# Two pre-norm layers of causal attention and feed-forward gating, sixteen batches

A Trainium2 kernel in raw Bass, and a series of changes to it. Each change is traced through the code, then its result is given.

Each batch is computed as a first half (layer norm, multi-query scores with a null key, a gated feed-forward) and a second half (normalisation, layer 1 attention, output), each a list of named steps with weights. `merged` interleaves the first half of one batch with the second half of the batch before it, so 16 batches take 17 trips, and the sync queue, ScalarE, VectorE and TensorE each walk the same list `trip.steps` in their own instruction stream. TensorE fills eight PSUM banks that `bank_plan` assigns from pools, in rotation within a pool. ScalarE and VectorE drain them, GpSimd takes small operations and the sync queue moves data. Order between engines comes from the counting semaphores `filled`, `drained` and the named ones, while several SBUF buffers are shared under two names and rely on the order of steps in the list.

## The inputs

The reference program's inputs, by name, type and shape:

~~~text
L0_attn_x: float32 [16, 512, 128]
L0_attn_Wq: float32 [128, 1024]
L0_attn_Wkv: float32 [128, 64]
L0_attn_null_kv: float32 [64]
L0_attn_Wout: float32 [1024, 128]
L0_ffn_w_gate: int32 [384, 128]
L0_ffn_w_up: int32 [384, 128]
L0_ffn_w_down: int32 [128, 384]
L1_attn_W_qkv: float32 [128, 384]
L1_attn_b_qkv: float32 [384]
L1_attn_W_proj: float32 [128, 128]
L1_attn_b_proj: float32 [128]
L1_ffn_Win: float32 [128, 64]
L1_ffn_bin_: float32 [64]
L1_ffn_W1: float32 [64, 16]
L1_ffn_b1: float32 [64, 16]
L1_ffn_W2: float32 [64, 16]
L1_ffn_b2: float32 [64]
L1_ffn_Wout: float32 [64, 128]
L1_ffn_bout: float32 [128]
~~~

## The kernel

This version passes the check below. Parts that the changes do not touch are left out, as marked.

~~~python
from contextlib import ExitStack
import numpy as np
import concourse.bass as bass
from concourse import mybir
F32 = mybir.dt.float32
F32R = mybir.dt.float32r
BF16 = mybir.dt.bfloat16
I32 = mybir.dt.int32
ALU = mybir.AluOpType
ACT = mybir.ActivationFunctionType
P = 128
B, T, D = 16, 512, 128
NB = T // P
H = 16
NG = 4
GH = H // NG
D0 = 64
D1 = D // H
HID = 384
NHID = HID // P
M1, IN1 = 64, 16
NE = M1 * IN1 // P
EPS = 1e-5
CHAIN = (10, 15)
RING = 6
NEG = -1e30
DEQ = 1.0 / 127.0
RES = {}
_at = 0
for _name, _n in [("ident", P), ("wkv", P), ("vs", P), ("maskq", T), ("maskk", P), ("onehot", NG * 32), ("lowmask", 3),
                  ("bqk", 2 * NG), ("bqk_low", 2 * NG), ("wv", P), ("bv", P), ("wp", P), ("bp", P), ("win", P),
                  ("bin", 1), ("w1", NE), ("b1", NE), ("w2", NE * 32), ("b2", 1), ("wo1", P), ("bout", P)]:
    RES[_name] = (_at, _at + _n)
    _at += _n
NRES = _at
STG = {"wq": (0, 2048), "qk": (2048, 3072), "sel": (3072, 4096), "exp": (4096, 5120)}
NSTG = 5120
ST2 = {"nullsel": (0, 1024), "null": (1024, 1088)}
NST2 = 1088
KOFF = (0, 512, 1024, 896)
def kw(kb):
    return T - P * kb
def units(layer, *heads):
    return [((kind, layer, h, u), 0.6) for u in range(3) for kind, h in heads]
def first_half():
    s = [(("ln", 0), 2), (("xt", 0), 3), (("kv",), 2), (("vs",), 2), (("prep0", 0), 2), (("prep0", 1), 2), (("prep0", 2), 2)]
    s += units(0, ("sm", 0)) + [(("prep0", 3), 2), (("gate", 0), 1), (("up", 0), 1)]
    s += units(0, ("sm", 1)) + [(("gate", 1), 1), (("up", 1), 1)]
    s += units(0, ("sm", 2)) + [(("gate", 2), 1), (("up", 2), 1)] + units(0, ("sm", 3))
    s += [(("max", 0, 0), 1), (("down",), 3), (("mt", 0, 0), 1), (("prep0", 4), 1)]
    for g in range(NG):
        h, more = GH * g, g + 1 < NG
        s += units(0, ("st", h), ("sm", h + 4)) if more else units(0, ("st", h))
        if more:
            s += [(("prep0", h + 5), 1)]
        s += units(0, ("st", h + 1), ("sm", h + 5)) if more else units(0, ("st", h + 1))
        if more:
            s += [(("prep0", h + 6), 1)]
        s += [(("av0", h // 2), 2.5)]
        s += units(0, ("st", h + 2), ("sm", h + 6)) if more else units(0, ("st", h + 2))
        if more:
            s += [(("prep0", h + 7), 1)]
        s += units(0, ("st", h + 3), ("sm", h + 7)) if more else units(0, ("st", h + 3))
        if more:
            s += [(("max", 0, g + 1), 0.5)]
        s += [(("av0", h // 2 + 1), 2.5)]
        if more:
            s += [(("mt", 0, g + 1), 0.5)]
            if g + 2 < NG:
                s += [(("prep0", h + 8), 1)]
        s += [(("den", g), 2.5)]
    return s + [(("denc",), 1)]
def second_half():
    s = [(("lt",), 3), (("rt",), 2)] + [(("norm", p), 1) for p in range(H // 2)] + [(("out0",), 9), (("ln", 1), 4), (("xt", 1), 3)]
    s += [(("prep1", 0), 3), (("v1",), 2), (("s1",), 2), (("ex", 0), 1), (("ex", 1), 1)] + units(1, ("sm", 0))
    s += [(("ex", 2), 1), (("ex", 3), 1)] + units(1, ("sm", 1)) + [(("con", 0), 1), (("ex", 4), 1), (("ex", 5), 1)]
    s += units(1, ("sm", 2)) + [(("ex", 6), 1), (("ex", 7), 1)] + units(1, ("sm", 3))
    s += [(("max", 1, 0), 1), (("con", 1), 1), (("mt", 1, 0), 1), (("prep1", 1), 2), (("ffo",), 2)]
    for g in range(NG):
        h, more = GH * g, g + 1 < NG
        for j in range(GH):
            s += units(1, ("st", h + j), ("sm", h + GH + j)) if more else units(1, ("st", h + j))
        if more:
            s += [(("max", 1, g + 1), 1)]
        s += [(("av1", g), 3)]
        if more:
            s += [(("mt", 1, g + 1), 1)]
        if g + 2 < NG:
            s += [(("prep1", g + 2), 2)]
    return s + [(("tr", n), 1) for n in range(NB)] + [(("att",), 2), (("proj",), 2)]
def merged(first, second, until=0.97):
    at, t = [], 0
    total = sum(w for _, w in first)
    for stp, w in first:
        at.append((t, 0, len(at), stp))
        t += w
    t, k = 0, until * total / sum(w for _, w in second)
    for stp, w in second:
        at.append((t * k, 1, len(at), stp))
        t += w
    order = [stp for *_, stp in sorted(at)]
    for one, other in ((("lt",), ("gate", 0)), (("out0",), ("down",)), (("down",), ("ex", 0)), (("vs",), ("xt", 1)),
                       (("xt", 0), ("ln", 1)), (("lt",), ("max", 0, 0)), (("proj",), ("denc",))):
        assert order.index(one) < order.index(other), (one, other)
    return order
def bank_plan(steps):
    uses, order = [0] * 8, {}
    turns = {"st": 0, "sm": 0, "any": 0}
    def take(name, pool):
        if pool == "st":
            bank = turns[pool] % 3
        elif pool == "sm":
            bank = 3 + turns[pool] % 2
        elif pool == "any":
            bank = 5 + turns[pool] % 2
        else:
            bank = 7
        if pool in turns:
            turns[pool] += 1
        order[name] = (bank, uses[bank])
        uses[bank] += 1
    for st in steps:
        kind = st[0]
        if kind in ("st", "sm"):
            take(st, kind)
        elif kind == "prep1":
            take(("prep1", "q", st[1]), "any")
            take(("prep1", "k", st[1]), "any")
        elif kind == "den":
            if st[1] == 0:
                take(("den",), "sums")
        elif kind not in ("ln", "max", "denc"):
            take(st, "any")
    return order, uses
class Trip:
    def __init__(self, steps, full, banks, bank_filled, bank_drained):
        self.steps = steps
        self.unit, self.uses = bank_plan(steps)
        self.full, self.banks, self.bank_filled, self.bank_drained = full, banks, bank_filled, bank_drained
        self.missing = [0] * 8
    def _before(self, i, b):
        return 0 if isinstance(i, int) and i == 0 else i * self.full[b] - self.missing[b]
    def _plan(self, name):
        return self.unit[name[0] if isinstance(name[0], tuple) else name]
    def has(self, *name):
        return name in self.unit
    def bank(self, *name):
        return self.banks[self._plan(name)[0]]
    def filled(self, *name):
        return self.bank_filled[self._plan(name)[0]]
    def drained(self, *name):
        return self.bank_drained[self._plan(name)[0]]
    def nth(self, i, *name):
        b, k = self._plan(name)
        return self._before(i, b) + (k + 1)
    def after(self, i, *name):
        b, k = self._plan(name)
        return self._before(i, b) + (k + 2)
    def distinct(self, own, *names):
        last = {}
        for name in names:
            b, k = self.unit[name]
            if b != (self.unit[own][0] if own else None) and k >= self.unit[last.get(b, name)][1]:
                last[b] = name
        return last.values()
    def earlier(self, i, b):
        return self._before(i, b) + 1
def two_layers(nc, x_d, res_d, stg_d, st2_d, wout_d, wg_d, wu_d, wd_d, out_d):
    with ExitStack() as ctx:
        def sb(name, shape, dt=F32):
            return ctx.enter_context(nc.sbuf_tensor(name, shape, dt))
        def sem(name):
            return ctx.enter_context(nc.semaphore(name))
# ... lines 174 to 189 left out
        k_lead, k_rest = sb("k_lead", [P, T], F32R), sb("k_rest", [P, T], F32R)
        v0, s_null = sb("v0", [P, NB, D0]), sb("s_null", [P, H, NB])
        cut, cut1 = sb("cut", [P, 2, T], F32R), sb("cut1", [P, T], F32R)
        q_two, q_max = sb("q_two", [P, RING, T], F32R), sb("q_max", [P, RING, T], F32R)
# ... lines 194 to 205 left out
        rt_r, rt_f = cut1, k1_st[:].bitcast(F32)
        gated0, f1 = sb("gated0", [P, T]), sb("f1", [P, T])
        hg, hidden, pieces = f1, o1[:, 0:NHID], o1
        th = att_t = den_s
        s_parts, att = cut1[:], xn[:].rearrange("p n (h d) -> p n h d", h=H)
        g1 = xf
        rec1 = sb("rec1", [P, 2, H])
        masked = sb("masked", [P, 2, T], BF16)
        banks = [ctx.enter_context(nc.psum_tensor(f"bank{n}", [P, T], F32)) for n in range(8)]
        stage = probs[0][:].rearrange("p h c -> p (h c)")
        stage2 = o0[:].rearrange("p h c -> p (h c)")
        stage_i = o1[:].rearrange("p h c -> p (h c)").bitcast(I32)
        def R(name):
            return res[:, RES[name][0]:RES[name][1]]
        ident = R("ident")
        counts = {}
        def counting(name, per, half=0, step=1, base=0):
            s = sem(name)
            counts[s.name] = per, half, step, base
            return s
        def count(i, s, n):
            per, half, step, base = counts[s.name]
            return i * (per * step) + (n + base - half * per) * step
# ... lines 229 to 265 left out
        def _(sp):
# ... lines 267 to 277 left out
            def trip_sp(i, trip):
                bank, filled, drained, nth, after, earlier = trip.bank, trip.filled, trip.drained, trip.nth, trip.after, trip.earlier
                for stp in trip.steps:
# ... lines 281 to 289 left out
                    elif kind == "prep0" and stp[1] % 2 == 1:
                        h = stp[1] - 1
                        r = h % RING
                        sp.wait_ge(drained("prep0", h + 1), after(i, "prep0", h + 1))
                        sp.sem_inc(passed, 1)
                        if h >= RING:
                            sp.wait_ge(drained("st", 0, h + 1 - RING, 2), after(i, "st", 0, h + 1 - RING, 2))
                            sp.sem_inc(passed, 1)
                        sp.dma_start(q_max[0:D0, r:r + 2, :].bitcast(F32), q_two[0:D0, r:r + 2, :].bitcast(F32)).then_inc(q_top, 16)
                    elif kind == "mt":
                        layer, g = stp[1:]
# ... lines 301 to 303 left out
                        if layer == 0:
                            for e in range(2):
                                r = (GH * g + 2 * e) % RING
                                sp.dma_start(q_max[D0:D0 + 2, r:r + 2, :].bitcast(F32), src[16 * e:16 * e + 16]).then_inc(q_rows, 16)
                        else:
                            for j in range(GH):
# ... lines 310 to 332 left out
        def _(pool):
# ... lines 334 to 343 left out
            pool.wait_ge(setup_g, 6)
            nc.gpsimd.memset(k_rest[D0:D0 + 2, :].bitcast(F32), -1.0).then_inc(setup_g, 1)
            pool.wait_ge(setup_g, 7)
            nc.gpsimd.memset(ones, 1.0).then_inc(setup_g, 1)
            pool.wait_ge(setup_g, 8)
            def rstd_of(i, layer):
                pool.wait_ge(var_made[layer], count(i, var_made[layer], 1))
                nc.gpsimd.tensor_tensor(rstd[:], var_e[:], half_neg[:], ALU.pow).then_inc(rstd_made[layer], 1)
# ... lines 352 to 358 left out
        def _(act):
            def copy(out, in_):
                return nc.scalar.activation(out, in_, ACT.Copy)
            act.wait_ge(loads, 16 * 7)
            act.wait_ge(setup_v, 1)
            act.wait_ge(setup_g, 8)
            def trip_act(i, trip):
                bank, filled, drained, nth, after, earlier = trip.bank, trip.filled, trip.drained, trip.nth, trip.after, trip.earlier
                for stp in trip.steps:
# ... lines 368 to 377 left out
                    elif kind == "prep0":
# ... lines 379 to 381 left out
                        if h >= 2:
                            act.wait_ge(drained("prep0", h - 2), after(i, "prep0", h - 2))
                        nc.scalar.activation(cut[:, cut_at[stp], :], ps[:], ACT.Copy,
                                             scale=R("lowmask")[:, 0:1]).then_inc(lead_made[0], 1)
                    elif kind == "prep1":
                        g = stp[1]
                        for n, which in enumerate("qk"):
# ... lines 389 to 394 left out
                            nc.scalar.activation(cut1[:], ps[:], ACT.Identity,
                                                                scale=R("lowmask")[:, 1 + n:2 + n],
                                                                bias=R("bqk_low")[:, NG * n + g:NG * n + g + 1]).then_inc(lead_made[1], 1)
                    elif kind == "mt":
                        layer, g = stp[1:]
                        act.wait_ge(filled(stp), nth(i, stp))
                        ps = bank(stp)
                        copy(max_t[layer][:, g % 2, :], ps[0:2 * GH * NB, 0:P]).then_inc(drained(stp), 1)
                        if layer == 0:
                            if g == 0 and trip.has("lt"):
                                act.wait_ge(rt_made, count(i, rt_made, 1))
                            act.wait_ge(p_arg_made, count(i, p_arg_made, g + 1))
                            nc.scalar.activation(p_null[:, GH * g:GH * g + GH, :], p_arg[:, GH * g:GH * g + GH, :],
                                                                  ACT.Exp, scale=D0 ** -0.5).then_inc(p_null_made, 1)
                    elif kind == "st":
                        layer, h, u = stp[1:]
                        scale = float(D0 if layer == 0 else D1) ** -0.5
                        if layer == 0 and u == 0 and not (trip is trips[0] and h < GH):
                            act.wait_ge(probs_used, count(i, probs_used, h // GH))
# ... lines 414 to 419 left out
                        nc.scalar.activation(pr[:, a:b], ps[:, 0:b - a], ACT.Exp, scale=scale).then_inc(drained(stp), 1)
                    elif kind == "gate":
                        act.wait_ge(filled(stp), nth(i, stp))
                        ps = bank(stp)
                        if stp[1] >= 1:
                            act.wait_ge(drained("gate", stp[1] - 1), after(i, "gate", stp[1] - 1))
                        nc.scalar.activation(th[:], ps[:], ACT.Tanh, scale=0.5).then_inc(th_made[0], 1)
                    elif kind == "down":
                        act.wait_ge(filled(stp), nth(i, stp))
                        ps = bank(stp)
                        nc.scalar.activation(th[:], ps[:], ACT.Tanh, scale=0.5).then_inc(th_made[0], 1)
                    elif kind == "av0":
                        act.wait_ge(filled(stp), nth(i, stp))
                        ps = bank(stp)
                        copy(o0[:, stp[1], :], ps[:]).then_inc(drained(stp), 1)
                    elif kind == "denc":
                        if trip.has("proj"):
                            act.wait_ge(out_made, count(i, out_made, 1))
                        act.wait_ge(filled("den"), nth(i, "den"))
# ... lines 439 to 445 left out
                    elif kind == "s1":
                        act.wait_ge(filled(stp), nth(i, stp))
                        ps = bank(stp)
                        nc.scalar.activation(s_parts, ps[:], ACT.Identity, bias=R("bin")).then_inc(lead_made[1], 1)
                    elif kind == "ex":
                        n = stp[1]
                        act.wait_ge(filled(stp), nth(i, stp))
# ... lines 453 to 468 left out
                        act.wait_ge(filled(stp), nth(i, stp))
                        ps = bank(stp)
                        copy(att_t[:], ps[:]).then_inc(drained(stp), 1)
            trip_act(0, trips[0])
            with act.Fori(1, B) as i:
                trip_act(i, trips[1])
            trip_act(B, trips[2])
        @block.vector
        def _(dve):
            v = nc.vector
            dve.wait_ge(loads, 16 * 7)
            n = 0
            def setup(ins):
                nonlocal n
                n += 1
                ins.then_inc(setup_b, 1)
                dve.wait_ge(setup_b, n)
            def stg(name):
                return stage[:, STG[name][0]:STG[name][1]]
            def cut_weights(lead, rest, full):
                setup(v.tensor_copy(lead, full))
                setup(v.tensor_tensor(rest, full, lead.bitcast(F32), ALU.subtract))
            cut_weights(wq_lead[:].rearrange("p h n -> p (h n)"), wq_rest[:].rearrange("p h n -> p (h n)"), stg("wq"))
            cut_weights(qk_lead[:].rearrange("p a g n -> p (a g n)"), qk_rest[:].rearrange("p a g n -> p (a g n)"), stg("qk"))
            setup(v.tensor_copy(sel[:].rearrange("p h n -> p (h n)"), stg("sel")))
            setup(v.tensor_copy(spread[:].rearrange("p h n -> p (h n)"), stg("exp")))
            setup(v.tensor_copy(ident_b[:], ident))
            setup(v.tensor_copy(maskk_b[:], R("maskk")))
            null_row = stage2[:, ST2["null"][0]:ST2["null"][1]]
            for h in range(H):
                setup(v.tensor_tensor(gated0[:, 0:D0], stg("wq")[:, P * h:P * h + D0], null_row, ALU.mult))
                setup(v.tensor_reduce(R("vs")[:, D0 + h:D0 + h + 1], gated0[:, 0:D0], mybir.AxisListType.X, ALU.add))
            deq = stage[:, 0:3 * HID]
            setup(v.tensor_copy(deq, stage_i[:, 0:3 * HID]))
            setup(v.tensor_scalar(deq, deq, DEQ, None, ALU.mult))
            cut_weights(wgu_lead[:].rearrange("p a c n -> p (a c n)"), wgu_rest[:].rearrange("p a c n -> p (a c n)"), deq[:, 0:2 * HID])
            setup(v.tensor_scalar(wdown[:].rearrange("p c n -> p (c n)"), deq[:, 2 * HID:3 * HID], 0.5, None, ALU.mult))
            dve.wait_ge(setup_p, 1)
            setup(v.tensor_copy(null_out[:], banks[0][:, 0:P]))
            v.tensor_copy(gated0[:, 0:1], ident[:, 0:1]).then_inc(setup_v, 1)
            def trip_dve(i, trip):
                bank, filled, drained, nth, after, earlier = trip.bank, trip.filled, trip.drained, trip.nth, trip.after, trip.earlier
                chained = [iter(range(1, n + 1)) for n in CHAIN]
                def layer_norm(src, layer):
                    for n in range(NB):
                        last = v.bn_stats(stats[:, n, :], src[:, n, :])
                    last.then_inc(dve_chain[layer], 1)
                    dve.wait_ge(dve_chain[layer], count(i, dve_chain[layer], next(chained[layer])))
                    dve.sem_inc(passed, 1)
                    for n in range(NB):
                        last = v.bn_aggr(mv[:, n, :], stats[:, n, :])
                    last.then_inc(dve_chain[layer], 1)
                    dve.wait_ge(dve_chain[layer], count(i, dve_chain[layer], next(chained[layer])))
                    v.tensor_scalar(var_e[:], mv[:, :, 1], EPS, None, ALU.add).then_inc(var_made[layer], 1)
                    dve.wait_ge(rstd_made[layer], count(i, rstd_made[layer], 1))
                    for n in range(NB):
                        last = v.tensor_scalar(xn[:, n, :], src[:, n, :], mv[:, n, 0:1], rstd[:, n:n + 1], ALU.subtract, ALU.mult)
                    last.then_inc(xn_made[layer], 1)
                for stp in trip.steps:
                    kind = stp[0]
                    if kind == "ln":
                        if stp[1] == 0:
                            dve.wait_ge(x_loaded, count(i, x_loaded, 1))
                        other = ("xt", 1 - stp[1])
                        if trip.has(*other) and trip.steps.index(other) < trip.steps.index(stp):
                            dve.wait_ge(filled(other), nth(i, other))
                        layer_norm((x_t, x1_t)[stp[1]], stp[1])
                    elif kind == "xt":
                        dve.wait_ge(lead_made[stp[1]], count(i, lead_made[stp[1]], lead_of[stp]))
                        ps = bank(stp)
                        v.tensor_tensor(x_rest[stp[1]][:], ps[:], x_lead[stp[1]][:].bitcast(F32), ALU.subtract).then_inc(drained(stp), 1)
                    elif kind == "kv":
                        dve.wait_ge(lead_made[0], count(i, lead_made[0], lead_of[stp]))
                        ps = bank(stp)
                        v.tensor_tensor(k_rest[0:D0, :], ps[0:D0, :], k_lead[0:D0, :].bitcast(F32), ALU.subtract).then_inc(drained(stp), 1)
                    elif kind == "vs":
                        dve.wait_ge(filled(stp), nth(i, stp))
                        ps = bank(stp)[:].rearrange("p (n c) -> p n c", n=NB)
                        v.tensor_copy(v0[:], ps[:, :, 0:D0])
                        v.tensor_copy(s_null[:].rearrange("p h n -> p n h"), ps[:, :, D0:D0 + H]).then_inc(drained(stp), 1)
                    elif kind == "prep0":
                        h = stp[1]
                        dve.wait_ge(lead_made[0], count(i, lead_made[0], lead_of[stp]))
                        ps = bank(stp)
                        if h >= RING:
                            dve.wait_ge(drained("st", 0, h - RING, 2), after(i, "st", 0, h - RING, 2))
                            dve.wait_ge(q_top, count(i, q_top, (h - RING) // 2 + 1))
                        v.tensor_tensor(q_two[:, h % RING, :], ps[:], cut[:, cut_at[stp], :].bitcast(F32), ALU.subtract).then_inc(drained(stp), 1)
                    elif kind == "prep1":
                        g = stp[1]
                        if g >= 2:
                            dve.wait_ge(drained("st", 1, GH * (g - 2) + 3, 2), after(i, "st", 1, GH * (g - 2) + 3, 2))
                        for n, (which, dst) in enumerate((("q", q1_st[:, g % 2, :]), ("k", k1_st[:]))):
                            dve.wait_ge(lead_made[1], count(i, lead_made[1], lead_of[stp] - 1 + n))
                            if g >= 1 and n == 1:
                                dve.wait_ge(k1_spread, count(i, k1_spread, GH * g))
                            v.scalar_tensor_tensor(dst, bank("prep1", which, g)[:], R("bqk")[:, NG * n + g:NG * n + g + 1],
                                                   cut1[:].bitcast(F32), ALU.add, ALU.subtract).then_inc(drained("prep1", which, g), 1)
                    elif kind == "sm":
                        layer, h, u = stp[1:]
                        dve.wait_ge(filled(stp), nth(i, stp))
                        ps = bank(stp)
                        out = masked[:, trip.unit[stp][0] - 3]
                        dve.sem_inc(passed, 1)
                        for qb in ((3,), (2, 0), (1,))[u]:
                            w, at = P * (qb + 1), (384 if qb == 0 else 0)
                            last = v.tensor_tensor_reduce(out[:, at:at + w], ps[:, at:at + w], R("maskq")[:, T - w:T], 1.0, -3e38,
                                                          ALU.add, ALU.max, rowmax[layer][:, h % GH, qb:qb + 1])
                        last.then_inc(drained(stp), 1)
                    elif kind == "max":
                        layer, g = stp[1:]
                        dve.wait_ge(drained("sm", layer, GH * g + 3, 2), after(i, "sm", layer, GH * g + 3, 2))
                        if layer == 0:
                            sn = s_null[:, GH * g:GH * g + GH, :]
                            v.tensor_tensor(rowmax[layer][:], rowmax[layer][:], sn, ALU.max).then_inc(dve_chain[layer], 1)
                            dve.wait_ge(dve_chain[layer], count(i, dve_chain[layer], next(chained[layer])))
                            mp = max_parts[0][:, g % 2, :].rearrange("p (e c h n) -> p c e (h n)", e=2, c=2, h=2)
                            lead, rest = mp[:, 0], mp[:, 1]
                        else:
                            mp = max_parts[1][:, g % 2, :].rearrange("p (h c n) -> p h c n", c=2, h=GH)
                            lead, rest = mp[:, :, 0], mp[:, :, 1]
                        if layer == 0:
                            v.tensor_tensor(p_arg[:, GH * g:GH * g + GH, :], sn, rowmax[layer][:], ALU.subtract).then_inc(p_arg_made, 1)
                        rows = rowmax[0][:].rearrange("p (e h) n -> p e (h n)", e=2) if layer == 0 else rowmax[1][:]
                        v.tensor_copy(lead.bitcast(F32R), rows).then_inc(dve_chain[layer], 1)
                        dve.wait_ge(dve_chain[layer], count(i, dve_chain[layer], next(chained[layer])))
                        v.tensor_tensor(rest, rows, lead, ALU.subtract).then_inc(parts_made[layer], 1)
                    elif kind == "gate":
                        dve.wait_ge(th_made[0], count(i, th_made[0], stp[1] + 1))
                        if stp[1] >= 1:
                            dve.wait_ge(drained("up", stp[1] - 1), after(i, "up", stp[1] - 1))
                        ps = bank(stp)
                        v.scalar_tensor_tensor(hg[:], th[:], 1.0, ps[:], ALU.add, ALU.mult).then_inc(drained(stp), 1)
                    elif kind == "up":
                        dve.wait_ge(filled(stp), nth(i, stp))
                        ps = bank(stp)
                        dve.wait_ge(drained("gate", stp[1]), after(i, "gate", stp[1]))
                        v.tensor_tensor(hidden[:, stp[1], :], ps[:], hg[:], ALU.mult).then_inc(drained(stp), 1)
                    elif kind == "down":
                        dve.wait_ge(th_made[0], count(i, th_made[0], NHID + 1))
                        ps = bank(stp)
                        v.scalar_tensor_tensor(gated0[:], th[:], 1.0, ps[:], ALU.add, ALU.mult).then_inc(drained(stp), 1)
                    elif kind == "lt":
                        dve.wait_ge(filled(stp), nth(i, stp))
                        ps = bank(stp)
# ... lines 614 to 619 left out
                        dve.wait_ge(drained(stp), after(i, stp))
                        v.tensor_tensor(den_t[:], den_t[:], p_null[:], ALU.add).then_inc(dve_chain[1], 1)
                        dve.wait_ge(dve_chain[1], count(i, dve_chain[1], next(chained[1])))
                        v.reciprocal(rec[:], den_t[:]).then_inc(dve_chain[1], 1)
# ... lines 624 to 628 left out
                        v.tensor_tensor(rt[:, :, 2 * H:3 * H], rec[:].rearrange("p h n -> p n h"),
                                                     p_null[:].rearrange("p h n -> p n h"), ALU.mult).then_inc(rt_made, 1)
                    elif kind == "norm":
                        dve.wait_ge(filled(stp), nth(i, stp))
                        ps = bank(stp)
                        v.tensor_tensor(o0[:, stp[1], :], ps[:], o0[:, stp[1], :], ALU.mult).then_inc(drained(stp), 1)
                    elif kind == "out0":
                        dve.wait_ge(filled(stp), nth(i, stp))
                        v.scalar_tensor_tensor(gated0[:], gated0[:], 0.5, bank(stp)[:], ALU.mult, ALU.mult).then_inc(drained(stp), 1)
                        dve.wait_ge(drained(stp), after(i, stp))
                        dve.wait_ge(x_reloaded, count(i, x_reloaded, 1))
                        v.tensor_tensor(x1_t[:].rearrange("p n d -> p (n d)"), x1_t[:].rearrange("p n d -> p (n d)"), gated0[:],
                                        ALU.add).then_inc(x1_made, 1)
                        dve.wait_ge(x1_made, count(i, x1_made, 1))
                    elif kind == "v1":
                        dve.wait_ge(filled(stp), nth(i, stp))
                        ps = bank(stp)
                        for n in range(NB):
                            last = v.tensor_tensor(v1[:, n, 0:H * (D1 + 1)].rearrange("p (h c) -> p h c", h=H)[:, :, 0:D1], ps[:, P * n:P * n + P].rearrange("p (h d) -> p h d", h=H),
                                                   R("bv").rearrange("p (h d) -> p h d", h=H), ALU.add)
                        last.then_inc(drained(stp), 1)
                    elif kind == "s1":
                        dve.wait_ge(lead_made[1], count(i, lead_made[1], lead_of[stp]))
                        ps = bank(stp)
                        v.scalar_tensor_tensor(s_parts[M1:P, :], ps[M1:P, :], R("bin")[M1:P], s_parts[M1:P, :].bitcast(F32),
                                                     ALU.add, ALU.subtract).then_inc(drained(stp), 1)
                    elif kind == "con" and stp[1] == 1:
                        dve.wait_ge(filled(stp), nth(i, stp))
                        dve.wait_ge(drained("con", 0), after(i, "con", 0))
                        v.tensor_tensor(g1[:], bank(stp)[:], g1[:], ALU.add).then_inc(drained(stp), 1)
                    elif kind == "ffo":
                        dve.wait_ge(filled(stp), nth(i, stp))
                        for n in range(NB):
                            last = v.tensor_tensor(f1[:, P * n:P * n + P], bank(stp)[:, P * n:P * n + P], R("bout"), ALU.add)
                        last.then_inc(drained(stp), 1)
                        dve.wait_ge(th_made[1], count(i, th_made[1], 1))
                        v.scalar_tensor_tensor(f1[:], th[:], 1.0, f1[:], ALU.add, ALU.mult).then_inc(dve_chain[1], 1)
                        dve.wait_ge(dve_chain[1], count(i, dve_chain[1], next(chained[1])))
                    elif kind == "tr":
# ... lines 668 to 673 left out
                        for g in range(NG):
                            last = v.tensor_tensor(a[:, g], ps[:, g, :, 0:D1],
                                                   rec1[:, n % 2, GH * g:GH * g + GH].unsqueeze(2).broadcast_to([P, GH, D1]), ALU.mult)
                        last.then_inc(drained(stp), 1)
                    elif kind == "proj":
                        dve.wait_ge(filled(stp), nth(i, stp))
                        for n in range(NB):
                            last = v.tensor_tensor(att_t[:, P * n:P * n + P], bank(stp)[:, P * n:P * n + P], R("bp"), ALU.add)
                        last.then_inc(drained(stp), 1)
                        dve.wait_ge(drained(stp), after(i, stp))
                        v.scalar_tensor_tensor(f1[:], f1[:], 0.5, att_t[:], ALU.mult, ALU.mult).then_inc(dve_chain[1], 1)
                        dve.wait_ge(dve_chain[1], count(i, dve_chain[1], next(chained[1])))
                        v.tensor_tensor(x1_t[:].rearrange("p n d -> p (n d)"), x1_t[:].rearrange("p n d -> p (n d)"),
                                        f1[:], ALU.add).then_inc(out_made, 1)
                for half in range(2):
                    assert next(chained[half], None) is None or not trip.has("lt" if half else "gate"), half
# ... lines 690 to 694 left out
        def _(pe):
# ... lines 696 to 699 left out
            last.then_inc(setup_p, 1)
            pe.wait_ge(setup_v, 1)
            pe.wait_ge(setup_g, 8)
            def trip_pe(i, trip):
                bank, filled, drained, nth, after, earlier = trip.bank, trip.filled, trip.drained, trip.nth, trip.after, trip.earlier
                def three(ps, w_lead, w_rest, x_l, x_r):
                    mm(ps, w_lead, x_l, start=True, stop=False)
                    mm(ps, w_rest, x_l, start=False, stop=False)
                    return mm(ps, w_lead, x_r, start=False, stop=True)
                for stp in trip.steps:
# ... lines 710 to 759 left out
                    elif kind == "mt":
# ... lines 761 to 763 left out
                        ps = bank(stp)
                        nc.tensor.transpose(ps[0:2 * GH * NB, 0:P], max_parts[layer][:, g % 2, :], ident).then_inc(filled(stp), 1)
                    elif kind == "st":
                        layer, h, u = stp[1:]
# ... lines 768 to 937 left out
def kernel(L0_attn_x, L0_attn_Wq, L0_attn_Wkv, L0_attn_null_kv, L0_attn_Wout, L0_ffn_w_gate, L0_ffn_w_up, L0_ffn_w_down,
# ... lines 939 to 1013 left out
    aps = [nc.dram_tensor(f"{n}_dram", v.shape, mybir.dt.from_np(v.dtype), kind="ExternalInput").ap() for n, v in arrays.items()]
    out = nc.dram_tensor("out", (B, T, D), F32, kind="ExternalOutput").ap()
# ... lines 1016 to 1019 left out
~~~

## The check

Each version is built for the chip and then run in the instruction-level simulator with its race detector on. The run must end, and the outputs must be finite and agree with the reference within bounds. A version can fail by a data race (a PSUM bank conflict among them), a semaphore race, a deadlock, NaN or inf, wrong values, a read of memory that it has not written, or a refusal by the build. The simulator fills memory that was never written with NaN and refuses most reads of bytes that still belong to an earlier tile.

## Change 1, to the kernel above

~~~diff
--- before.py
+++ after.py
@@ -44,15 +44,16 @@
     return [((kind, layer, h, u), 0.6) for u in range(3) for kind, h in heads]
 def first_half():
     s = [(("ln", 0), 2), (("xt", 0), 3), (("kv",), 2), (("vs",), 2), (("prep0", 0), 2), (("prep0", 1), 2), (("prep0", 2), 2)]
-    s += units(0, ("sm", 0)) + [(("prep0", 3), 2), (("gate", 0), 1), (("up", 0), 1)]
-    s += units(0, ("sm", 1)) + [(("gate", 1), 1), (("up", 1), 1)]
-    s += units(0, ("sm", 2)) + [(("gate", 2), 1), (("up", 2), 1)] + units(0, ("sm", 3))
-    s += [(("max", 0, 0), 1), (("down",), 3), (("mt", 0, 0), 1), (("prep0", 4), 1)]
+    s += units(0, ("sm", 0)) + [(("prep0", 3), 2)] + units(0, ("sm", 1)) + [(("gate", 0), 1), (("up", 0), 1)]
+    s += units(0, ("sm", 2)) + [(("gate", 1), 1), (("up", 1), 1)] + units(0, ("sm", 3))
+    s += [(("max", 0, 0), 1), (("gate", 2), 1), (("mt", 0, 0), 1), (("up", 2), 1), (("prep0", 4), 1)]
     for g in range(NG):
         h, more = GH * g, g + 1 < NG
         s += units(0, ("st", h), ("sm", h + 4)) if more else units(0, ("st", h))
         if more:
             s += [(("prep0", h + 5), 1)]
+        if g == 0:
+            s += [(("down",), 3)]
         s += units(0, ("st", h + 1), ("sm", h + 5)) if more else units(0, ("st", h + 1))
         if more:
             s += [(("prep0", h + 6), 1)]
@@ -98,11 +99,7 @@
     for stp, w in second:
         at.append((t * k, 1, len(at), stp))
         t += w
-    order = [stp for *_, stp in sorted(at)]
-    for one, other in ((("lt",), ("gate", 0)), (("out0",), ("down",)), (("down",), ("ex", 0)), (("vs",), ("xt", 1)),
-                       (("xt", 0), ("ln", 1)), (("lt",), ("max", 0, 0)), (("proj",), ("denc",))):
-        assert order.index(one) < order.index(other), (one, other)
-    return order
+    return [stp for *_, stp in sorted(at)]
 def bank_plan(steps):
     uses, order = [0] * 8, {}
     turns = {"st": 0, "sm": 0, "any": 0}
@@ -496,8 +493,8 @@
             setup(v.tensor_copy(maskk_b[:], R("maskk")))
             null_row = stage2[:, ST2["null"][0]:ST2["null"][1]]
             for h in range(H):
-                setup(v.tensor_tensor(gated0[:, 0:D0], stg("wq")[:, P * h:P * h + D0], null_row, ALU.mult))
-                setup(v.tensor_reduce(R("vs")[:, D0 + h:D0 + h + 1], gated0[:, 0:D0], mybir.AxisListType.X, ALU.add))
+                setup(v.tensor_tensor(masked[:, 0, 0:D0], stg("wq")[:, P * h:P * h + D0], null_row, ALU.mult))
+                setup(v.tensor_reduce(R("vs")[:, D0 + h:D0 + h + 1], masked[:, 0, 0:D0], mybir.AxisListType.X, ALU.add))
             deq = stage[:, 0:3 * HID]
             setup(v.tensor_copy(deq, stage_i[:, 0:3 * HID]))
             setup(v.tensor_scalar(deq, deq, DEQ, None, ALU.mult))
@@ -505,7 +502,7 @@
             setup(v.tensor_scalar(wdown[:].rearrange("p c n -> p (c n)"), deq[:, 2 * HID:3 * HID], 0.5, None, ALU.mult))
             dve.wait_ge(setup_p, 1)
             setup(v.tensor_copy(null_out[:], banks[0][:, 0:P]))
-            v.tensor_copy(gated0[:, 0:1], ident[:, 0:1]).then_inc(setup_v, 1)
+            v.tensor_copy(masked[:, 0, 0:1], ident[:, 0:1]).then_inc(setup_v, 1)
             def trip_dve(i, trip):
                 bank, filled, drained, nth, after, earlier = trip.bank, trip.filled, trip.drained, trip.nth, trip.after, trip.earlier
                 chained = [iter(range(1, n + 1)) for n in CHAIN]
~~~

The change schedules the `gate` and `up` steps later, moves `down` into the first head group, drops the order assertions in `merged`, and uses `masked` instead of `gated0` as setup scratch. Two things are to be checked: whether `down` has read `hidden` before `ex` writes `pieces` into the same `o1`, and whether the `R("vs")` columns summed from bf16 products in `masked` stay accurate enough.

`merged` starts each step at the sum of the weights before it and scales the second half by 0.97 * 131.6 / 139.6, which is 0.914. In the new list `down` starts at 37.8: 33.2 up to the group loop, 3.6 for the first `st` and `sm` units, 1 for `prep0` 5. `ex` 0 to 3 start at 36, 37, 39.8 and 40.8 of their half, so at 32.9, 33.8, 36.4 and 37.3. `hidden` is `o1[:, 0:NHID]` and `pieces` is `o1`. ScalarE's `down` step waits for `filled(stp)`, which shows that the matmuls have read `hidden`; it now stands behind four `ex` steps. `up` 2 starts at 31.2, so a complete `hidden` is overwritten.

Each bf16 product in `masked` moves by less than 1/256 of itself, the sum is fp32, and `setup` waits after every instruction. The null logit of a softmax row shifts slightly, and the row's weights with it, so this place holds.

From trip 1 on, `down` contracts the previous batch's `ex` values. They pass through `th` and `gated0` into `out0` and `x1_t`, and the output is wrong.

Verdict: it gives wrong values.

Result: the version gave wrong values.

~~~text
output 0 (16, 512, 128): relative error 1.324e+00 (under 2e-2 is asked for); farthest at (8, 11, 77): 219915.4375 for -114419.3046875
~~~

## Change 2, to the kernel above

~~~diff
--- before.py
+++ after.py
@@ -496,8 +496,8 @@
             setup(v.tensor_copy(maskk_b[:], R("maskk")))
             null_row = stage2[:, ST2["null"][0]:ST2["null"][1]]
             for h in range(H):
-                setup(v.tensor_tensor(gated0[:, 0:D0], stg("wq")[:, P * h:P * h + D0], null_row, ALU.mult))
-                setup(v.tensor_reduce(R("vs")[:, D0 + h:D0 + h + 1], gated0[:, 0:D0], mybir.AxisListType.X, ALU.add))
+                setup(v.tensor_tensor(masked[:, 0, 0:D0], stg("wq")[:, P * h:P * h + D0], null_row, ALU.mult))
+                setup(v.tensor_reduce(R("vs")[:, D0 + h:D0 + h + 1], masked[:, 0, 0:D0], mybir.AxisListType.X, ALU.add))
             deq = stage[:, 0:3 * HID]
             setup(v.tensor_copy(deq, stage_i[:, 0:3 * HID]))
             setup(v.tensor_scalar(deq, deq, DEQ, None, ALU.mult))
~~~

The change puts the setup products of `stg("wq")` and `null_row` into the bf16 buffer `masked` instead of the fp32 `gated0`, and `tensor_reduce` sums them from there. Two things are to be checked: whether the `R("vs")` columns, and `s_null` and `p_arg` after them, stay within bounds with bf16 products, and whether `setup_b` orders each write of `masked` against the neighbouring reads.

`masked` is BF16, with 8 significant bits, so each of the 64 products of a column moves by less than 1/256 of itself. `tensor_reduce` sums them in fp32 into the fp32 columns `D0 + h` of `R("vs")`; the value columns 0:64 are untouched. The 16 columns feed `s_null`, then `rowmax` and `p_arg`. A moved maximum is subtracted throughout a row and cancels in `rec`, since `den_t` includes `p_null`. What remains is the exponent of `p_null`, scaled by `D0 ** -0.5`, which is 1/8. A shift d there moves the null weight p by about p(1-p)d, at most d/4, and the row's other weights by as much in total. The roundings differ in sign, so d is of the order of a thousandth of a scaled null score, which stays well within the bounds for scores of moderate size.

`setup` gives each instruction `.then_inc(setup_b, 1)` followed by `dve.wait_ge(setup_b, n)`. The Trainium skill's page "VectorE: DVE Perf Modes" says that same-engine reads after writes need such a semaphore. Each product thus completes before its reduction, and each reduction before the next head's product, over all 32 instructions. Among the later printed lines only `sm` writes `masked`, and none reads it.

Verdict: it passes the check.

Result: the version passed the check.

## Change 3, to the kernel above

~~~diff
--- before.py
+++ after.py
@@ -572,7 +572,7 @@
                         dve.sem_inc(passed, 1)
                         for qb in ((3,), (2, 0), (1,))[u]:
                             w, at = P * (qb + 1), (384 if qb == 0 else 0)
-                            last = v.tensor_tensor_reduce(out[:, at:at + w], ps[:, at:at + w], R("maskq")[:, T - w:T], 1.0, -3e38,
+                            last = v.tensor_tensor_reduce(ps[:, at:at + w], ps[:, at:at + w], R("maskq")[:, T - w:T], 1.0, -3e38,
                                                           ALU.add, ALU.max, rowmax[layer][:, h % GH, qb:qb + 1])
                         last.then_inc(drained(stp), 1)
                     elif kind == "max":
~~~

The change makes the `sm` step's `tensor_tensor_reduce` write its masked scores back over the PSUM range it reads, instead of into `masked`. Two things are to be checked: whether each `qb` slice is read into `rowmax` without having been altered by another slice's write, and whether `drained` keeps the next matmul into that bank behind the write and no later result depends on the values left there.

`ps` is one bank of 512 fp32 values. `u` 0 takes `qb` 3 at 0:512, `u` 1 takes `qb` 2 at 0:384 and `qb` 0 at 384:512, `u` 2 takes `qb` 1 at 0:256. The slices of `u` 1 are disjoint, and within a slice input and output name the same column, so each element is read before its own replacement. The maximum goes to `rowmax` in another buffer. The Trainium skill's page "PSUM — Partial Sum Buffer" allows VectorE 4-byte writes and one PSUM tensor input; here the type is fp32 and the mask is in SBUF.

`last.then_inc(drained(stp), 1)` stays on the last instruction, so the count that released the bank behind the read now follows the write as well. VectorE's queue is strict FIFO, and `max` already relies on that for the `qb` 2 maximum. The same page says VectorE writes change no `has_written` bit. The next score matmul therefore treats the masked values as it treated raw old scores, which it had to replace. No printed line reads `masked`, or the drained bank before its next fill.

Verdict: it passes the check.

Result: the version passed the check.

## Change 4, to the kernel above

~~~diff
--- before.py
+++ after.py
@@ -505,7 +505,7 @@
             setup(v.tensor_scalar(wdown[:].rearrange("p c n -> p (c n)"), deq[:, 2 * HID:3 * HID], 0.5, None, ALU.mult))
             dve.wait_ge(setup_p, 1)
             setup(v.tensor_copy(null_out[:], banks[0][:, 0:P]))
-            v.tensor_copy(gated0[:, 0:1], ident[:, 0:1]).then_inc(setup_v, 1)
+            v.tensor_copy(masked[:, 0, 0:1], ident[:, 0:1]).then_inc(setup_v, 1)
             def trip_dve(i, trip):
                 bank, filled, drained, nth, after, earlier = trip.bank, trip.filled, trip.drained, trip.nth, trip.after, trip.earlier
                 chained = [iter(range(1, n + 1)) for n in CHAIN]
~~~

The change points the last setup copy, the one that increments `setup_v`, at one column of the bf16 buffer `masked` instead of the fp32 `gated0`. Two things are to be checked: whether the first `sm` write into `masked[:, 0]` is ordered after this copy although the Vector engine does not wait on `setup_v`, and whether no later step depends on the value that the copy left in `gated0`.

The copy writes `masked[:, 0, 0:1]` and increments `setup_v` on completion. The first `sm` unit has turn 0, hence bank 3 and index `trip.unit[stp][0] - 3`, which is 0; with `w` of 512 it writes over that column. Ahead of it in `first_half` stands `prep0` 0, where VectorE waits on `lead_made[0]`. ScalarE increments that semaphore in its own `prep0` step, and ScalarE passes `act.wait_ge(setup_v, 1)` before `trip_act(0, trips[0])`. TensorE passes `pe.wait_ge(setup_v, 1)` before its first trip too, and the `sm` step waits for `filled(stp)`. The copy is complete before either chain reaches the `sm` write.

The printed readers of `gated0` are the setup reductions, which `setup` waits for ahead of the copy, and `out0`. `down` writes all 512 columns of `gated0[:]` from `th` and its bank without reading the old contents. `merged` asserts `out0` before `down`, so `out0` reads what the previous trip's `down` wrote. The identity column never reaches a result, and the waiting engines use only the count.

Verdict: it passes the check.

Result: the version passed the check.

## Change 5, to the kernel above

~~~diff
--- before.py
+++ after.py
@@ -44,15 +44,16 @@
     return [((kind, layer, h, u), 0.6) for u in range(3) for kind, h in heads]
 def first_half():
     s = [(("ln", 0), 2), (("xt", 0), 3), (("kv",), 2), (("vs",), 2), (("prep0", 0), 2), (("prep0", 1), 2), (("prep0", 2), 2)]
-    s += units(0, ("sm", 0)) + [(("prep0", 3), 2), (("gate", 0), 1), (("up", 0), 1)]
-    s += units(0, ("sm", 1)) + [(("gate", 1), 1), (("up", 1), 1)]
-    s += units(0, ("sm", 2)) + [(("gate", 2), 1), (("up", 2), 1)] + units(0, ("sm", 3))
-    s += [(("max", 0, 0), 1), (("down",), 3), (("mt", 0, 0), 1), (("prep0", 4), 1)]
+    s += units(0, ("sm", 0)) + [(("prep0", 3), 2)] + units(0, ("sm", 1)) + [(("gate", 0), 1), (("up", 0), 1)]
+    s += units(0, ("sm", 2)) + [(("gate", 1), 1), (("up", 1), 1)] + units(0, ("sm", 3))
+    s += [(("max", 0, 0), 1), (("gate", 2), 1), (("mt", 0, 0), 1), (("up", 2), 1), (("prep0", 4), 1)]
     for g in range(NG):
         h, more = GH * g, g + 1 < NG
         s += units(0, ("st", h), ("sm", h + 4)) if more else units(0, ("st", h))
         if more:
             s += [(("prep0", h + 5), 1)]
+        if g == 0:
+            s += [(("down",), 3)]
         s += units(0, ("st", h + 1), ("sm", h + 5)) if more else units(0, ("st", h + 1))
         if more:
             s += [(("prep0", h + 6), 1)]
@@ -98,11 +99,7 @@
     for stp, w in second:
         at.append((t * k, 1, len(at), stp))
         t += w
-    order = [stp for *_, stp in sorted(at)]
-    for one, other in ((("lt",), ("gate", 0)), (("out0",), ("down",)), (("down",), ("ex", 0)), (("vs",), ("xt", 1)),
-                       (("xt", 0), ("ln", 1)), (("lt",), ("max", 0, 0)), (("proj",), ("denc",))):
-        assert order.index(one) < order.index(other), (one, other)
-    return order
+    return [stp for *_, stp in sorted(at)]
 def bank_plan(steps):
     uses, order = [0] * 8, {}
     turns = {"st": 0, "sm": 0, "any": 0}
~~~

The change schedules the `gate` and `up` steps later, moves `down` behind the first `st` units of the first head group, and removes the order assertions from `merged`. Two things are to be checked: whether `out0` has read the previous batch's `gated0` before `down` overwrites it, and whether `down` has read `hidden` before `ex` writes `pieces` into the same `o1`.

`out0` starts at 13 in the second half, and `merged` scales that half by 0.97 * 131.6 / 139.6, or 0.914, which gives 11.9. `down` starts at 37.8: 33.2 up to the loop, 3.6 for six `st` and `sm` units, 1 for `prep0` 5. Both use `gated0` on VectorE, and `out0` ends with a wait on `x1_made` behind its last read. The previous batch's `gated0` is therefore finished with when `down` writes.

`hidden` is `o1[:, 0:NHID]`, three slots of the `o1` that is also `pieces`. `up` 2 starts at 31.2. `ex` 0 to 3 stand at 36, 37, 39.8 and 40.8, scaled to 32.9, 33.8, 36.4 and 37.3, all ahead of `down`. ScalarE walks the list in order, and its wait for `filled(stp)` in `down`, the sign that the matmuls have read `hidden`, comes behind these four steps. The assertion `(("down",), ("ex", 0))` that would object is deleted.

In trips 1 to 15 `down` multiplies its weights with the previous batch's `ex` values, and `gated0`, `x1_t` and the output are wrong.

Verdict: it gives wrong values.

Result: the version gave wrong values.

~~~text
output 0 (16, 512, 128): relative error 1.324e+00 (under 2e-2 is asked for); farthest at (8, 11, 77): 219968.40625 for -114419.3046875
~~~
